# A change to a kernel

A Trainium2 kernel in raw Bass. Each change is traced through the code before it is run; then its result is given, and at the end why.

## The inputs

The reference program's inputs, by name, type and shape:

~~~text
x: float32 [4, 1024, 512]
cond_2048: float32 [4, 1024]
cond_1024: float32 [4, 512]
L0_cond_norm1_g: float32 [512]
L0_cond_norm1_b: float32 [512]
L0_cond_norm2_g: float32 [512]
L0_cond_norm2_b: float32 [512]
L0_cond_Wx: float32 [1024, 512]
L0_cond_bx: float32 [1024]
L0_cond_Wz: float32 [1024, 512]
L0_cond_bz: float32 [1024]
L0_cond_Wf: float32 [512, 1024]
L0_cond_bf: float32 [512]
L0_cond_Wada: float32 [1536, 1024]
L0_cond_bada: float32 [1536]
L0_cond_Wc1: float32 [1024, 1024]
L0_cond_bc1: float32 [1024]
L0_cond_Wc2: float32 [1024, 1024]
L0_cond_bc2: float32 [1024]
L0_cond_Wdbc1: float32 [96, 1024]
L0_cond_Wdt1: float32 [1024, 64]
L0_cond_bdt1: float32 [1024]
L0_cond_Alog1: float32 [1024, 16]
L0_cond_Dp1: float32 [1024]
L0_cond_Wdbc2: float32 [96, 1024]
L0_cond_Wdt2: float32 [1024, 64]
L0_cond_bdt2: float32 [1024]
L0_cond_Alog2: float32 [1024, 16]
L0_cond_Dp2: float32 [1024]
~~~

## The kernel

This version passes the check below. Parts that the changes do not touch are left out, as marked.

~~~python
import concourse.bass as bass
from concourse import mybir
from contextlib import ExitStack
fp32 = mybir.dt.float32
ALU = mybir.AluOpType
ACT = mybir.ActivationFunctionType
B, S, D, E, N, R = 4, 1024, 512, 1024, 16, 64
P = 128
TC = 512
NC = B * S // TC
DT = D // P
ET = E // P
KE = E // P
TB = TC // P
NG = 4
GR = N // NG
RD = R + 2 * N
SEGS = 4
HALF = [0, 1, 1, 0]
UPB = SEGS * ET
LOW = -40.0
EPS = 1e-5
PA, PBZ, PBD, PDP, PBX, NP_ = 0, N, N + 1, N + 2, N + 3, N + 4
class Count:
    def __init__(self, b, i, per_b, per_i, c):
        self.b, self.i, self.per_b, self.per_i, self.c = b, i, per_b, per_i, c
    def __add__(self, o):
        if isinstance(o, int):
            return Count(self.b, self.i, self.per_b, self.per_i, self.c + o)
        return Count(self.b, self.i, self.per_b + o.per_b, self.per_i + o.per_i, self.c + o.c)
    def __sub__(self, o):
        return self + o * -1
    def __mul__(self, k):
        return Count(self.b, self.i, self.per_b * k, self.per_i * k, self.c * k)
    __rmul__ = __mul__
    def value(self):
        assert self.c >= 0 and self.per_b >= 0 and self.per_i >= 0
        v = self.c
        if self.per_i:
            v = self.i * self.per_i + v
        if self.per_b:
            v = self.b * self.per_b + v
        return v
def value(x):
    return x if isinstance(x, int) else x.value()
def setup_kernel(nc, t, scratch):
    with ExitStack() as ctx:
        def sb(name, shape):
            return ctx.enter_context(nc.sbuf_tensor(name, shape, fp32))
        def sem(name):
            return ctx.enter_context(nc.semaphore(name))
        gate = t["gate"]
        ident = t["ident"]
        xn2 = sb("xn2", [P, NC * TB, D])
        wada = xn2[:, 0:24, :].rearrange("p a d -> p (a d)").rearrange("p (k m) -> p k m", k=KE)
        wz = sb("wz", [P, KE, D])
        gs = sb("gs", [P, B, 2, D])
        wct = sb("wct", [P, 2, KE, P])
        wcz = sb("wcz", [P, 2, D])
        wczt = sb("wczt", [P, 2, D])
        xin = sb("xin", [P, 2, TB, D])
        xsk = sb("xsk", [P, TB, D])
        wdbc = sb("wdbc", [P, 2, KE, RD])
        wproj = sb("wproj", [P, 2, DT, RD])
        dbo = sb("dbo", [RD, 2, TC])
        bfb = sb("bfb", [P, D])
        par = sb("par", [P, 2, ET, NP_])
# ... lines 68 to 71 left out
        bz = sb("bz", [P, KE])
        dbias = sb("dbias", [RD, 2])
        st = sb("st", [P, TB, 6])
        mv = sb("mv", [P, TB, 2])
        ve = sb("ve", [P, TB])
        rs = sb("rs", [P, TB])
        mhalf = sb("mhalf", [P, TB])
        pad = sb("pad", [P, 1])
        gain = sb("gain", [P, D])
        shift = sb("shift", [P, D])
        ps = [ctx.enter_context(nc.psum_tensor(f"ps{i}", [P, TC], fp32)) for i in range(8)]
        c_in, wada_in, rows_in, fold_in, cols_in = (sem(n) for n in
                                                    ("c_in", "wada_in", "rows_in", "fold_in", "cols_in"))
        wz_in = sem("wz_in")
        wct_in = [sem(f"wct_in{j}") for j in range(2)]
        id_ready, gs_out, gs_in, par_out = (sem(n) for n in ("id_ready", "gs_out", "gs_in", "par_out"))
        cc_step, silu_ready, ada_mm, row_step, par_ready = (sem(n) for n in (
            "cc_step", "silu_ready", "ada_mm", "row_step", "par_ready"))
        gate_ready, fold_mm, wcz_ready, bcz_ready, wczt_mm, wczt_ready = (sem(n) for n in (
            "gate_ready", "fold_mm", "wcz_ready", "bcz_ready", "wczt_mm", "wczt_ready"))
        proj_ready, bias_ready, bias_mm = (sem(n) for n in ("proj_ready", "bias_ready", "bias_mm"))
        wcz_out = [sem(f"wcz_out{j}") for j in range(2)]
        x_in = [sem(f"x_in{j}") for j in range(2)]
        stats_step, ve_ready, rs_ready, gain_ready, n1_ready, x1_ready, xsk_ready, n2_ready, xsk_out = (
            sem(n) for n in ("stats_step", "ve_ready", "rs_ready", "gain_ready", "n1_ready", "x1_ready",
                             "xsk_ready", "n2_ready", "xsk_out"))
        xnt_mm, xnt_ready, dbc_mm, dbo_ready = (sem(n) for n in (
            "xnt_mm", "xnt_ready", "dbc_mm", "dbo_ready"))
        xnt_out = sem("xnt_out")
        dbo_out = [sem(f"dbo_out{j}") for j in range(2)]
        block = ctx.enter_context(nc.Block())
        def xn_tile(c, d):
            return xn2[:, TB * c:TB * (c + 1), d * P:(d + 1) * P]
        NF = 2 * ET
        FA = 4
        FX = NF + 1 - NC
        @block.sync
        def _(sp):
            sp.dma_start(ct[:], t["cT"]).then_inc(c_in, 16)
            def load_small():
                for n, (src, m) in enumerate((("g1", 0), ("b1", 0), ("bada", 0), ("bada", 1))):
                    sp.dma_start(rows[:, n, :], t[src][m * D:(m + 1) * D].partition_broadcast(B)).then_inc(rows_in, 16)
                sp.dma_start(bz[:], t["bz"]).then_inc(fold_in, 16)
                sp.dma_start(wdbc[:], t["wdbcT"]).then_inc(fold_in, 16)
                sp.dma_start(par[:], t["par"]).then_inc(fold_in, 16)
                for n, name in enumerate(("g2", "b2", "bgate")):
                    sp.dma_start(cols[:, n, :], t[name]).then_inc(cols_in, 16)
                sp.dma_start(bfb[:], t["bf"].partition_broadcast(P)).then_inc(cols_in, 16)
            def gain_round_trip():
                sp.wait_ge(row_step, 4)
                sp.dma_start(scratch["gs"], rows[:, 4:6, :]).then_inc(gs_out, 16)
                sp.wait_ge(gs_out, 16)
                sp.dma_start(gs[:].rearrange("p b m d -> p (b m d)"),
                             scratch["gs"].rearrange("b m d -> (b m d)").partition_broadcast(P)).then_inc(gs_in, 16)
            def store_tokens(c):
                sp.wait_ge(xnt_ready, DT * (c + 1))
                for d in range(DT):
                    sp.dma_start(scratch["xn"][c, :, d, :].rearrange("p (j t) -> p j t", j=TB),
                                 xn_tile(c, d)).then_inc(xnt_out, 16)
            for f in range(NF):
                if f >= 2:
                    sp.wait_ge(bias_mm, f - 1)
                sp.dma_start(wct[:, f % 2], t["wcT"][f]).then_inc(wct_in[f % 2], 16)
                if f == 1:
                    load_small()
                if f in (1, 2):
                    half = slice((f - 1) * KE // 2, f * KE // 2)
                    sp.dma_start(wada[:, half, :], t["wadaT"][:, half, :]).then_inc(wada_in, 16)
                if f == FA + 1:
                    gain_round_trip()
                if f >= FX + 1:
                    store_tokens(f - FX - 1)
                if f >= 3:
                    g = f - 3
                    sp.wait_ge(wczt_ready, g + 1)
                    sp.dma_start(scratch["wz"][g], wczt[:, g % 2, :]).then_inc(wcz_out[g % 2], 16)
            for c in range(NF - FX - 1, NC):
                store_tokens(c)
            for g in range(NF - 3, NF):
                sp.wait_ge(wczt_ready, g + 1)
                sp.dma_start(scratch["wz"][g], wczt[:, g % 2, :]).then_inc(wcz_out[g % 2], 16)
            sp.wait_ge(par_ready, 2)
            sp.wait_ge(bcz_ready, NF)
            sp.dma_start(scratch["par"].rearrange("f p n -> p f n"),
                         par[:].rearrange("p a e n -> p (a e) n")).then_inc(par_out, 16)
            for c in range(NC):
                for d in range(2):
                    sp.wait_ge(dbo_ready, 2 * c + d + 1)
                    sp.dma_start(scratch["dl"][d, c], dbo[0:R, d, :]).then_inc(dbo_out[d], 16)
                    sp.dma_start(scratch["bc"][d, c], dbo[R:RD, d, :]).then_inc(dbo_out[d], 16)
            sp.wait_ge(par_out, 16)
            for j in range(2):
                sp.wait_ge(wcz_out[j], 16 * NF // 2)
                sp.wait_ge(dbo_out[j], 32 * NC)
            sp.wait_ge(xnt_out, 16 * DT * NC)
        @block.gpsimd
        def _(pool):
            nc.gpsimd.memset(mhalf[:], -0.5)
            nc.gpsimd.memset(ident[:], 0.0).then_inc(id_ready, 1)
            pool.wait_ge(id_ready, 1)
            nc.gpsimd.affine_select(out=ident[:], in_=ident[:], compare_op=ALU.not_equal, fill=1.0, base=0,
                                    pattern=[[-1, P]], channel_multiplier=1).then_inc(id_ready, 1)
            pool.wait_ge(wada_in, 32)
            for k in range(2):
                pool.dma_start(xin[:, k], t["x"][k]).then_inc(x_in[k], 16)
            pool.wait_ge(gs_in, 16)
            pool.wait_ge(cols_in, 64)
            with pool.Fori(0, NC // 2) as b:
                for k in range(2):
                    c = 2 * b + k
                    for half in range(2):
                        pool.wait_ge(ve_ready, 2 * c + half + 1)
                        nc.gpsimd.tensor_tensor(rs[:], ve[:], mhalf[:], ALU.pow).then_inc(rs_ready, 1)
                    pool.wait_ge(x1_ready, TB * c + TB)
                    pool.wait_ge(xsk_out, 16 * c)
                    for j in range(TB):
                        last = nc.gpsimd.tensor_tensor(xsk[:, j, :], xin[:, k, j, :], bfb[:], ALU.add)
                    last.then_inc(xsk_ready, 1)
                    pool.wait_ge(xsk_ready, c + 1)
                    pool.dma_start(scratch["xs"][c], xsk[:]).then_inc(xsk_out, 16)
                    pool.wait_ge(n2_ready, TB * (c + 1))
                    pool.dma_start(xin[:, k], t["x"][c + 2]).then_inc(x_in[k], 16)
            for k in range(2):
                pool.wait_ge(x_in[k], 16 * (NC // 2 + 1))
            pool.wait_ge(xsk_out, 16 * NC)
        @block.scalar
        def _(act):
            act.dma_start(wz[:], t["Wz"]).then_inc(wz_in, 16)
            nc.scalar.preload_act_table_set("natural_log_exp_and_others")
            act.wait_ge(cc_step, 1)
            nc.scalar.activation(cc[:], cc[:], ACT.Exp, scale=-1.0).then_inc(cc_step, 1)
            act.wait_ge(cc_step, 2)
            nc.scalar.activation(cc[:], cc[:], ACT.Ln, bias=1.0).then_inc(cc_step, 1)
            act.wait_ge(cc_step, 3)
            nc.scalar.activation(cc[:], cc[:], ACT.Exp, scale=-1.0).then_inc(cc_step, 1)
            act.wait_ge(fold_in, 48)
            nc.scalar.activation(par[:, :, :, PA:PA + N].rearrange("p a e n -> p (a e) n"),
                                 par[:, :, :, PA:PA + N].rearrange("p a e n -> p (a e) n"),
                                 ACT.Exp).then_inc(par_ready, 1)
            act.wait_ge(cols_in, 64)
            def transposed_tokens(c):
                for d in range(DT):
                    act.wait_ge(xnt_mm, DT * c + d + 1)
                    nc.scalar.activation(xn_tile(c, d), ps[7][:].rearrange("p (j t) -> p j t", j=TB), ACT.Identity,
                                         scale=cols[:, 0, d:d + 1], bias=cols[:, 1, d:d + 1]).then_inc(xnt_ready, 1)
            for f in range(NF + 1):
                if f >= FX:
                    transposed_tokens(f - FX)
                if f < NF:
                    act.wait_ge(fold_mm, f + 1)
                    if f >= 2:
                        act.wait_ge(wczt_mm, f - 1)
                    nc.scalar.activation(wcz[:, f % 2, :], ps[f % 2][:], ACT.Copy).then_inc(wcz_ready, 1)
                    act.wait_ge(bias_mm, f + 1)
                    bcz = par[:, f // ET, f % ET, PBZ:PBZ + 1]
                    nc.scalar.activation(bcz, ps[4][:, f:f + 1], ACT.Identity, bias=bcz).then_inc(bcz_ready, 1)
                if f >= 1:
                    act.wait_ge(wczt_mm, f)
                    if f >= 3:
                        act.wait_ge(wcz_out[(f - 1) % 2], 16 * ((f - 1) // 2))
                    nc.scalar.activation(wczt[:, (f - 1) % 2, :], ps[2 + (f - 1) % 2][:], ACT.Copy).then_inc(wczt_ready, 1)
        @block.vector
        def _(dve):
            dve.wait_ge(c_in, 16)
            nc.vector.tensor_scalar(cc[:], ct[:], LOW, None, ALU.max).then_inc(cc_step, 1)
            dve.wait_ge(cc_step, 4)
            nc.vector.tensor_tensor(ct[:], ct[:], cc[:], ALU.mult).then_inc(silu_ready, 1)
            dve.wait_ge(par_ready, 1)
            nc.vector.tensor_scalar(par[:, :, :, PA:PA + N].rearrange("p a e n -> p (a e) n"),
                                    par[:, :, :, PA:PA + N].rearrange("p a e n -> p (a e) n"),
                                    -1.0, None, ALU.mult).then_inc(par_ready, 1)
            dve.wait_ge(ada_mm, 3)
            dve.wait_ge(rows_in, 64)
            nc.vector.scalar_tensor_tensor(out=rows[:, 3, :], in0=ps[7][0:B, :], scalar=1.0, in1=rows[:, 3, :],
                                           op0=ALU.add, op1=ALU.add).then_inc(row_step, 1)
            nc.vector.tensor_tensor(rows[:, 2, :], ps[6][0:B, :], rows[:, 2, :], ALU.add).then_inc(row_step, 1)
            dve.wait_ge(row_step, 2)
            nc.vector.tensor_tensor(rows[:, 4, :], rows[:, 0, :], rows[:, 3, :], ALU.mult)
            nc.vector.tensor_tensor(rows[:, 1, :], rows[:, 1, :], rows[:, 3, :], ALU.mult).then_inc(row_step, 1)
            dve.wait_ge(row_step, 3)
            nc.vector.tensor_tensor(rows[:, 5, :], rows[:, 1, :], rows[:, 2, :], ALU.add).then_inc(row_step, 1)
            dve.wait_ge(cols_in, 64)
            for d in range(DT):
                nc.vector.tensor_scalar(gate[:, :, d], ps[4][:, NF + d * B:NF + (d + 1) * B], cols[:, 2, d:d + 1], None,
                                        ALU.add).then_inc(gate_ready, 1)
            dve.wait_ge(gs_in, 16)
            def normalise(c, b, k):
                for half in range(2):
                    for j in range(TB):
                        if half == 0 and j == 0:
                            dve.wait_ge(x_in[k], 16 * (b + 1))
                        if half == 1:
                            dve.wait_ge(x1_ready, TB * c + j + 1)
                        nc.vector.bn_stats(st[:, j, :], xin[:, k, j, :]).then_inc(stats_step, 1)
                    dve.wait_ge(stats_step, 16 * c + 8 * half + TB)
                    nc.vector.memset(pad[:], 0.0)
                    for j in range(TB):
                        nc.vector.bn_aggr(mv[:, j, :], st[:, j, :]).then_inc(stats_step, 1)
                    dve.wait_ge(stats_step, 16 * c + 8 * half + 8)
                    nc.vector.tensor_scalar(ve[:], mv[:, :, 1], EPS, None, ALU.add).then_inc(ve_ready, 1)
                    if half == 0:
                        for j in range(TB):
                            nc.vector.scalar_tensor_tensor(out=xin[:, k, j, :], in0=xin[:, k, j, :], scalar=mv[:, j, 0:1],
                                                           in1=gain[:], op0=ALU.subtract, op1=ALU.mult).then_inc(n1_ready, 1)
                        dve.wait_ge(rs_ready, 2 * c + 1)
                        for j in range(TB):
                            dve.wait_ge(n1_ready, TB * c + j + 1)
                            nc.vector.scalar_tensor_tensor(out=xin[:, k, j, :], in0=xin[:, k, j, :], scalar=rs[:, j:j + 1],
                                                           in1=shift[:], op0=ALU.mult, op1=ALU.add).then_inc(x1_ready, 1)
                    else:
                        dve.wait_ge(rs_ready, 2 * c + 2)
                        for j in range(TB):
                            nc.vector.tensor_scalar(xn2[:, bass.ds(TB * c + j, 1), :], xin[:, k, j, :], mv[:, j, 0:1],
                                                    rs[:, j:j + 1], ALU.subtract, ALU.mult).then_inc(n2_ready, 1)
            with dve.Fori(0, NC // 2) as b:
                nc.vector.tensor_copy(gain[:], gs[:, bass.ds(b, 1), 0, :])
                nc.vector.tensor_copy(shift[:], gs[:, bass.ds(b, 1), 1, :]).then_inc(gain_ready, 1)
                dve.wait_ge(gain_ready, b + 1)
                for k in range(2):
                    normalise(2 * b + k, b, k)
            for d in range(2):
                dve.wait_ge(wczt_mm, ET * (d + 1))
                nc.vector.tensor_copy(wproj[:, d].rearrange("p a r -> p (a r)"), ps[5 + d][:, 0:DT * RD]).then_inc(proj_ready, 1)
            for d in range(2):
                nc.vector.tensor_copy(dbias[:, d:d + 1], ps[5 + d][0:RD, DT * RD:DT * RD + 1]).then_inc(bias_ready, 1)
            dve.wait_ge(bias_ready, 2)
            for c in range(NC):
                for d in range(2):
                    dve.wait_ge(dbc_mm, 2 * c + d + 1)
                    if c >= 1:
                        dve.wait_ge(dbo_out[d], 32 * c)
                    nc.vector.tensor_scalar(dbo[:, d, :], ps[d][0:RD, :], dbias[:, d:d + 1], None,
                                            ALU.add).then_inc(dbo_ready, 1)
        @block.tensor
        def _(pe):
            def modulate():
                pe.wait_ge(silu_ready, 1)
                pe.wait_ge(wada_in, 32)
                pe.wait_ge(bcz_ready, FA)
                for d in range(DT):
                    for k in range(KE):
                        last = nc.tensor.matmul(ps[4][:, NF + d * B:NF + (d + 1) * B],
                                                wada[:, k, 2 * D + d * P:2 * D + (d + 1) * P],
                                                ct[:, k * B:(k + 1) * B], start=(k == 0), stop=(k == KE - 1),
                                                skip_group_check=True)
                last.then_inc(ada_mm, 1)
                for m in range(2):
                    for k in range(KE):
                        last = nc.tensor.matmul(ps[6 + m][0:B, :], ct[:, k * B:(k + 1) * B], wada[:, k, m * D:(m + 1) * D],
                                                start=(k == 0), stop=(k == KE - 1))
                    last.then_inc(ada_mm, 1)
            def transposed(f):
                d, e = f // ET, f % ET
                pe.wait_ge(wcz_ready, f + 1)
                if f >= 2:
                    pe.wait_ge(wczt_ready, f - 1)
                for k in range(DT):
                    last = nc.tensor.matmul(ps[2 + f % 2][:, k * P:(k + 1) * P], wcz[:, f % 2, k * P:(k + 1) * P],
                                            ident[:], start=True, stop=True, is_transpose=True)
                for k in range(DT):
                    nc.tensor.matmul(ps[5 + d][:, k * RD:(k + 1) * RD], wcz[:, f % 2, k * P:(k + 1) * P],
                                     wdbc[:, d, e, :], start=(e == 0 and k == 0), stop=(e == ET - 1),
                                     skip_group_check=True)
                pe.wait_ge(bcz_ready, f + 1)
                last = nc.tensor.matmul(ps[5 + d][0:RD, DT * RD:DT * RD + 1], wdbc[:, d, e, :],
                                        par[:, d, e, PBZ:PBZ + 1], start=False, stop=(e == ET - 1),
                                        skip_group_check=True)
                last.then_inc(wczt_mm, 1)
            def transpose_tokens(c, d):
                pe.wait_ge(n2_ready, TB * (c + 1))
                if c + d > 0:
                    pe.wait_ge(xnt_ready, DT * c + d)
                for j in range(TB):
                    last = nc.tensor.matmul(ps[7][:, j * P:(j + 1) * P], xn2[:, TB * c + j, d * P:(d + 1) * P],
                                            ident[:], start=True, stop=True, is_transpose=True)
                last.then_inc(xnt_mm, 1)
            pe.wait_ge(wz_in, 16)
            pe.wait_ge(id_ready, 2)
            for f in range(NF + 1):
                if f == FA:
                    modulate()
                if f < NF:
                    pe.wait_ge(wct_in[f % 2], 16 * (f // 2 + 1))
                    if f >= 2:
                        pe.wait_ge(wcz_ready, f - 1)
                for k in range(KE):
                    if f < NF:
                        last = nc.tensor.matmul(ps[f % 2][:], wct[:, f % 2, k, :], wz[:, k, :],
                                                start=(k == 0), stop=(k == KE - 1))
                        if k == KE - 1:
                            last.then_inc(fold_mm, 1)
                    if f >= FX and k % 2 == 1:
                        transpose_tokens(f - FX, k // 2)
                if f >= 1:
                    transposed(f - 1)
                if f == FA:
                    pe.wait_ge(gate_ready, DT)
                    pe.wait_ge(row_step, 2)
                if f == 0:
                    pe.wait_ge(fold_in, 48)
                if f < NF:
                    for k in range(KE):
                        last = nc.tensor.matmul(ps[4][:, f:f + 1], wct[:, f % 2, k, :], bz[:, k:k + 1],
                                                start=(k == 0), stop=(k == KE - 1), skip_group_check=True)
                    last.then_inc(bias_mm, 1)
            pe.wait_ge(wcz_ready, NF)
            pe.wait_ge(proj_ready, 2)
            pe.wait_ge(xnt_ready, DT * NC)
            for c in range(NC):
                for d in range(2):
                    if c >= 1:
                        pe.wait_ge(dbo_ready, 2 * (c - 1) + d + 1)
                    for k in range(DT):
                        last = nc.tensor.matmul(ps[d][0:RD, :], wproj[:, d, k, :], xn_tile(c, k),
                                                start=(k == 0), stop=(k == DT - 1))
                    last.then_inc(dbc_mm, 1)
def ssm_kernel(nc, t, scratch):
    with ExitStack() as ctx:
        def sb(name, shape):
            return ctx.enter_context(nc.sbuf_tensor(name, shape, fp32))
        def sem(name):
            return ctx.enter_context(nc.semaphore(name))
        gate, ident = t["gate"], t["ident"]
        bcb = sb("bcb", [P, 2, GR, NG, TC])
        decay = sb("decay", [P, 2, NG, TC])
        state = sb("state", [P, GR, NG, TC])
        xn = sb("xn", [P, 2, DT, TC])
        dl = sb("dl", [R, 2, TC])
        wzs = sb("wzs", [P, 2, D])
        wdt = sb("wdt", [R, 2, P])
        wtail = sb("wtail", [P, 2, D])
# ... lines 403 to 412 left out
        yps = [ctx.enter_context(nc.psum_tensor(f"yps{j}", [P, TC], fp32)) for j in range(2)]
        zps = ctx.enter_context(nc.psum_tensor("zps", [P, TC], fp32))
        dps = ctx.enter_context(nc.psum_tensor("dps", [P, TC], fp32))
        ops = [ctx.enter_context(nc.psum_tensor(f"ops{d}", [P, TC], fp32)) for d in range(DT)]
        unit_in, tail_in, xn_in, ym_in, ym_out = ([sem(f"{n}{j}") for j in range(2)] for n in (
            "unit_in", "tail_in", "xn_in", "ym_in", "ym_out"))
        b_in = [sem(f"b_in{g}") for g in range(GR)]
        c_in = [sem(f"c_in{g}") for g in range(GR)]
        xskip_in, res_in, res_out = sem("xskip_in"), sem("res_in"), sem("res_out")
        z_mm, d_mm, group_done, tr_mm, tail_mm, init_mm = (sem(n) for n in (
            "z_mm", "d_mm", "group_done", "tr_mm", "tail_mm", "init_mm"))
        u_ready, d_read, soft_step, soft_ready, ud_ready, decay_ready, mx_ready, sig_step, sig_ready = (
            sem(n) for n in ("u_ready", "d_read", "soft_step", "soft_ready", "ud_ready", "decay_ready",
                             "mx_ready", "sig_step", "sig_ready"))
        delta_ready, du_ready, scanned, prod_ready, y_read, clamp_ready, act_ready, y_ready, res_ready = (
            sem(n) for n in ("delta_ready", "du_ready", "scanned", "prod_ready", "y_read",
                             "clamp_ready", "act_ready", "y_ready", "res_ready"))
        carried, saved, dbu_ready = sem("carried"), sem("saved"), sem("dbu_ready")
        block = ctx.enter_context(nc.Block())
        def done(count):
            return value(count + 1)
        class Unit:
            def __init__(self, b, db, s, i, n, final=False):
                def count(per_b, per_i, c):
                    return Count(b, i, per_b, per_i if n in (1, 2) else 0, c + db * per_b)
# ... lines 438 to 462 left out
        def units(eng, unit):
            def rest(b, final):
                for s in range(SEGS):
                    if s > 0:
                        unit(Unit(b, 0, s, None, 0, final))
                    with eng.Fori(0, (ET - 2) // 2) as i:
                        unit(Unit(b, 0, s, i, 1, final))
                        unit(Unit(b, 0, s, i, 2, final))
                    unit(Unit(b, 0, s, None, ET - 1, final))
            unit(Unit(0, 0, 0, None, 0))
            with eng.Fori(0, B - 1) as b:
                rest(b, False)
                unit(Unit(b, 1, 0, None, 0))
            rest(B - 1, True)
            return Unit(B - 1, 0, SEGS - 1, None, ET - 1, True)
        @block.sync
        def _(sp):
            for s in (res_out, *ym_out):
                sp.sem_inc(s, 16)
            def row(count):
                v = value(count)
                return v if isinstance(v, int) else sp.snap(v)
            def load_weights(j, tile):
                sp.dma_start(wzs[:, j, :], scratch["wz"][tile]).then_inc(unit_in[j], 16)
                sp.dma_start(wdt[:, j, :], t["wdtT"][tile]).then_inc(unit_in[j], 16)
            def load_parameters(j, tile):
                sp.dma_start(par[:, j, :], scratch["par"][tile]).then_inc(unit_in[j], 16)
            def load_tokens(chunk, s):
                sp.dma_start(xn[:, s % 2], scratch["xn"][chunk]).then_inc(xn_in[s % 2], 16)
                sp.dma_start(dl[:, s % 2, :], scratch["dl"][s // 2, chunk]).then_inc(xn_in[s % 2], 16)
            def load_row_group(which, chunk, s, g):
                rows = scratch["bc"][s // 2, chunk, N * which + NG * g:N * which + NG * (g + 1), :]
                sp.dma_start(bcb[:, which, g].rearrange("p n t -> p (n t)"),
                             rows.rearrange("n t -> (n t)").partition_broadcast(P)
                             ).then_inc((b_in, c_in)[which][g], 16)
# ... lines 498 to 503 left out
            def reload_rows(which, g, q, chunk, s):
                sp.wait_ge((dbu_ready, prod_ready)[which], value(GR * q + g + 1))
                load_row_group(which, chunk, s, g)
            def unit(x):
# ... lines 508 to 522 left out
                if x.first:
# ... lines 524 to 529 left out
                    if x.backward:
                        sp.wait_ge(init_mm, done(x.w))
                        sp.dma_start(xskip[:], scratch["xs"][chunk]).then_inc(xskip_in, 16)
                if x.last and x.s == 3:
                    store_result(row(x.b * 2 + HALF[2]), x.w)
# ... lines 535 to 537 left out
                if x.prev_forward:
                    sp.wait_ge(act_ready, stored)
                    sp.dma_start(scratch["ym"][HALF[x.prev_s], prev_tile],
                                 ym[:, 1 - x.j]).then_inc(ym_out[1 - x.j], 16)
                if x.backward:
# ... lines 543 to 546 left out
                    else:
                        sp.wait_ge(y_ready, done(x.v - 1))
                    sp.dma_start(ym[:, x.j], scratch["ym"][HALF[x.s], tile]).then_inc(ym_in[x.j], 16)
                if x.first and x.s == 0 and x.has_prev:
                    store_result(before, x.w)
# ... lines 552 to 554 left out
            def store_result(chunk, segments):
                sp.wait_ge(res_ready, done(DT * segments))
                sp.dma_start(t["out"][chunk], res[:]).then_inc(res_out, 16)
# ... lines 558 to 560 left out
            for j in range(2):
                sp.wait_ge(ym_out[j], 16 * (ET * B + 1))
        @block.tensor
        def _(pe):
            pe.sem_inc(group_done, GR)
            for s in (tail_mm, init_mm, tr_mm):
                pe.sem_inc(s, 1)
            def delta_product(j, s, q, qs, b_seg):
                pe.wait_ge(unit_in[j], value(48 * (qs + 1)))
                pe.wait_ge(xn_in[s % 2], value(32 * (b_seg + 1)))
                pe.wait_ge(d_read, done(q))
                nc.tensor.matmul(dps[:], wdt[:, j, :], dl[:, s % 2, :], start=True, stop=True).then_inc(d_mm, 1)
            def z_product(j, s):
                for k in range(DT):
                    last = nc.tensor.matmul(zps[:], wzs[:, j, k * P:(k + 1) * P], xn[:, s % 2, k, :],
                                            start=(k == 0), stop=(k == DT - 1))
                last.then_inc(z_mm, 1)
            def transpose_y(j, q):
                pe.wait_ge(y_read, value(q + 3))
                for k in range(TB):
                    last = nc.tensor.matmul(zps[:, k * P:(k + 1) * P], ym[:, j, 0, k * P:(k + 1) * P], ident[:],
                                            start=True, stop=True, is_transpose=True)
                last.then_inc(tr_mm, 1)
            def project(j, v, qs, stop):
                pe.wait_ge(tail_in[j], value(16 * (qs + 1)))
                pe.wait_ge(y_ready, done(v + 1))
                for d in range(DT):
                    last = nc.tensor.matmul(ops[d][:], wtail[:, j, d * P:(d + 1) * P], ygate[:, j, :],
                                            start=False, stop=stop, skip_group_check=True)
                last.then_inc(tail_mm, 1)
            def transpose_group(j, q, g):
                pe.wait_ge(prod_ready, value(GR * q + g + 1))
                for n in range(NG):
                    for k in range(TB):
                        last = nc.tensor.matmul(yps[j][:, k * P:(k + 1) * P], state[:, g, n, k * P:(k + 1) * P],
                                                ident[:], start=False, stop=(g == GR - 1 and n == NG - 1),
                                                is_transpose=True, skip_group_check=True)
                last.then_inc(group_done, 1)
            def unit(x):
# ... lines 600 to 611 left out
                for g in range(GR):
                    if g == 0:
                        pe.wait_ge(ud_ready, value(x.q + 1))
                        pe.wait_ge(y_read, value(x.q + 1))
                        for k in range(TB):
                            nc.tensor.matmul(yps[x.j][:, k * P:(k + 1) * P], ud[:, x.j, k * P:(k + 1) * P], ident[:],
                                             start=(k == 0), stop=False, is_transpose=True, skip_group_check=True)
                    if g == 0 and x.has_next and (x.prev_backward or not x.backward):
# ... lines 620 to 647 left out
        def _(act):
            nc.scalar.preload_act_table_set("natural_log_exp_and_others")
            for s in (d_read, u_ready, decay_ready, mx_ready):
                act.sem_inc(s, 1)
            def start_delta(j, q, qs):
                act.wait_ge(unit_in[j], value(48 * (qs + 1)))
                act.wait_ge(d_mm, value(q + 1))
                nc.scalar.activation(soft[:], dps[:], ACT.Abs, bias=par[:, j, PBD:PBD + 1]).then_inc(soft_step, 1)
                nc.scalar.activation(delta[:, j, :], dps[:], ACT.Relu, bias=par[:, j, PBD:PBD + 1]).then_inc(d_read, 1)
                act.wait_ge(soft_step, value(2 * q + 1))
                nc.scalar.activation(soft[:], soft[:], ACT.Exp, scale=-1.0).then_inc(soft_step, 1)
                act.wait_ge(soft_step, value(2 * q + 2))
                nc.scalar.activation(soft[:], soft[:], ACT.Ln, bias=1.0).then_inc(soft_ready, 1)
            def read_z(j, q):
                act.wait_ge(z_mm, value(q + 1))
                nc.scalar.activation(u[:, j, :], zps[:], ACT.Identity, bias=par[:, j, PBZ:PBZ + 1]).then_inc(u_ready, 1)
                act.wait_ge(u_ready, done(q + 1))
                if q != 0:
                    act.wait_ge(group_done, value(GR * q))
                nc.scalar.activation(ud[:, j, :], u[:, j, :], ACT.Copy, scale=par[:, j, PDP:PDP + 1]).then_inc(ud_ready, 1)
            def unit(x):
                for g in range(GR):
                    if g == 0:
                        act.wait_ge(delta_ready, value(x.q + 1))
                    act.wait_ge(scanned, value(GR * x.q + g + 1))
                    for n in range(NG):
                        m = NG * g + n
                        last = nc.scalar.activation(decay[:, g % 2, n, :], delta[:, x.j, :], ACT.Exp,
                                                    scale=par[:, x.j, PA + m:PA + m + 1])
                    last.then_inc(decay_ready, 1)
                    if g == 1 and x.has_next:
                        act.wait_ge(decay_ready, done(GR * x.q))
                        start_delta(1 - x.j, x.q + 1, x.next_qs)
                    if g == 2 and x.has_next:
                        read_z(1 - x.j, x.q + 1)
                    if g == 2 and x.prev_forward:
                        if x.prev_s == 0:
                            act.wait_ge(y_ready, done(2 * ET * x.b))
                        act.wait_ge(ym_out[1 - x.j], value(16 * (x.prev_qs - x.b * ET + 1)))
                        act.wait_ge(group_done, value(GR * (x.q + 1)))
                        act.wait_ge(y_read, value(x.q + 1))
                        nc.scalar.activation(ym[:, 1 - x.j, 0, :], yps[1 - x.j][:], ACT.Copy).then_inc(y_read, 1)
                    if g == 3 and x.prev_forward:
                        act.wait_ge(clamp_ready, value(x.f))
                        nc.scalar.activation(sig[:], sig[:], ACT.Exp, scale=-1.0).then_inc(sig_step, 1)
                        act.wait_ge(sig_step, value(2 * x.f - 1))
                        nc.scalar.activation(sig[:], sig[:], ACT.Ln, bias=1.0).then_inc(sig_step, 1)
                        act.wait_ge(sig_step, value(2 * x.f))
                        nc.scalar.activation(sig[:], sig[:], ACT.Exp, scale=-1.0).then_inc(sig_ready, 1)
                if not x.backward:
                    act.wait_ge(tail_mm, done(x.q + 1))
                    act.wait_ge(act_ready, done(x.f))
                    nc.scalar.activation(mx[:], zps[:], ACT.Identity, bias=par[:, x.j, PBX:PBX + 1]).then_inc(mx_ready, 1)
            start_delta(0, 0, 0)
            read_z(0, 0)
            units(act, unit)
        @block.gpsimd
        def _(pool):
            def unit(x):
                for g in range(GR):
                    if g == 0:
                        pool.wait_ge(delta_ready, value(x.q + 1))
                        pool.wait_ge(u_ready, done(x.q + 1))
                        nc.gpsimd.tensor_tensor(du[:, x.j, :], delta[:, x.j, :], u[:, x.j, :], ALU.mult).then_inc(du_ready, 1)
                        pool.wait_ge(du_ready, value(x.q + 1))
                    pool.wait_ge(b_in[g], value(16 * (x.b * SEGS + x.s + 1)))
                    pool.wait_ge(group_done, value(GR * x.q + g + 1))
                    nc.gpsimd.tensor_tensor(state[:, g], bcb[:, 0, g],
                                            du[:, x.j:x.j + 1, :].broadcast_to([P, NG, TC]),
                                            ALU.mult).then_inc(dbu_ready, 1)
            units(pool, unit)
        @block.vector
        def _(dve):
# ... lines 721 to 724 left out
            def finish_delta(j, q):
                dve.wait_ge(soft_ready, value(q + 1))
                nc.vector.tensor_tensor(delta[:, j, :], delta[:, j, :], soft[:], ALU.add).then_inc(delta_ready, 1)
            def sum_y(j, q, qs, b):
                dve.wait_ge(group_done, value(GR * (q + 2)))
                dve.wait_ge(ym_in[j], value(16 * (qs - b * ET - ET + 1)))
                dve.wait_ge(y_read, value(q + 2))
                nc.vector.tensor_tensor(ym[:, j, 0, :], yps[j][:], ym[:, j, 0, :], ALU.add).then_inc(y_read, 1)
            def gate_y(j, v, tails):
                dve.wait_ge(tr_mm, done(v + 1))
                dve.wait_ge(tail_mm, done(tails))
                nc.vector.tensor_tensor(ygate[:, j, :], zps[:], ym[:, j, 1, :], ALU.mult).then_inc(y_ready, 1)
            def results(b, w, tails):
                dve.wait_ge(tail_mm, done(tails))
                dve.wait_ge(res_in, value(16 * (w + 1)))
                for d in range(DT):
                    nc.vector.scalar_tensor_tensor(out=res[:, d, :], in0=ops[d][:], scalar=gate[:, bass.ds(value(b), 1), d],
                                                   in1=res[:, d, :], op0=ALU.mult, op1=ALU.add).then_inc(res_ready, 1)
            def unit(x):
                step = -1 if x.backward else 1
                second = x.s % 2 == 1
                firsts = x.direction * ET + x.tile
                def scan(g, n):
                    m = NG * g + n
                    h = state[:, g, n, ::step]
                    return nc.vector.tensor_tensor_scan(h, decay[:, g % 2, n, ::step], h,
                                                        first_state[:, x.j, m:m + 1] if second else 0.0,
                                                        ALU.mult, ALU.add)
                def save_carry(g):
                    edge = 0 if x.backward else TC - 1
                    dve.wait_ge(scanned, value(GR * x.q + g + 3))
                    if x.first and g == 0:
                        dve.wait_ge(carried, done(ET * x.direction))
                    nc.vector.tensor_copy(carry[:, bass.ds(value(x.tile * N + NG * g), NG)],
                                          state[:, g, :, edge]).then_inc(saved, 1)
                def product(g):
                    dve.wait_ge(c_in[g], value(16 * (x.b * SEGS + x.s + 1)))
                    dve.wait_ge(scanned, value(GR * x.q + g + 3))
                    if not second:
                        dve.wait_ge(saved, value(firsts * GR + g + 1))
                    nc.vector.tensor_tensor(state[:, g], state[:, g], bcb[:, 1, g], ALU.mult).then_inc(prod_ready, 1)
                if second:
                    dve.wait_ge(carried, done(firsts + 1))
                for g in range(GR):
# ... lines 769 to 776 left out
                    if g == 0 and x.prev_forward:
                        dve.wait_ge(mx_ready, done(x.f))
                        dve.wait_ge(act_ready, done(x.f - 1))
                        nc.vector.tensor_scalar(sig[:], mx[:], LOW, None, ALU.max).then_inc(clamp_ready, 1)
                    if g == 1 and x.prev_backward:
                        sum_y(1 - x.j, x.q - 1, x.prev_qs, x.prev_b)
# ... lines 783 to 810 left out
def build(nc, t):
    with ExitStack() as ctx:
        scratch = {
            "gs": nc.dram_tensor("gs_s", (B, 2, D), fp32).ap(),
            "wz": nc.dram_tensor("wz_s", (2 * ET, P, D), fp32).ap(),
            "par": nc.dram_tensor("par_s", (2 * ET, P, NP_), fp32).ap(),
            "xn": nc.dram_tensor("xn_s", (NC, P, DT, TC), fp32).ap(),
            "dl": nc.dram_tensor("dl_s", (2, NC, R, TC), fp32).ap(),
            "bc": nc.dram_tensor("bc_s", (2, NC, 2 * N, TC), fp32).ap(),
            "xs": nc.dram_tensor("xs_s", (NC, P, TB, D), fp32).ap(),
            "ym": nc.dram_tensor("ym_s", (2, ET, P, 2, TC), fp32).ap(),
        }
        t["gate"] = ctx.enter_context(nc.sbuf_tensor("gate", [P, B, DT], fp32))
        t["ident"] = ctx.enter_context(nc.sbuf_tensor("ident", [P, P], fp32))
        setup_kernel(nc, t, scratch)
        ssm_kernel(nc, t, scratch)
def kernel(**inputs):
# ... lines 828 to 831 left out
    def tiles(m):
        return m.reshape(m.shape[0] // P, P, *m.shape[1:]).swapaxes(0, 1)
# ... lines 834 to 857 left out
    for name, v in arrays.items():
        v = np.ascontiguousarray(v)
        feed[f"in_{name}"] = v
        t[name] = nc.dram_tensor(f"in_{name}", v.shape, mybir.dt.from_np(v.dtype), kind="ExternalInput").ap()
    t["out"] = nc.dram_tensor("out_t", (NC, P, DT, TC), fp32, kind="ExternalOutput").ap()
# ... lines 863 to 866 left out
~~~

## The check

Each version is built for the chip and then run in the instruction-level simulator with its race detector on. The run must end, and the outputs must be finite and agree with the reference within bounds. A version can fail by a data race, a semaphore race, a deadlock, NaN or inf, wrong values, a read of memory that it has not written, or a refusal by the build. The simulator fills memory that was never written with NaN and refuses most reads of bytes that still belong to an earlier tile.

## Change 1, to the kernel above

~~~diff
--- before.py
+++ after.py
@@ -89,21 +89,22 @@
             "cc_step", "silu_ready", "ada_mm", "row_step", "par_ready"))
         gate_ready, fold_mm, wcz_ready, bcz_ready, wczt_mm, wczt_ready = (sem(n) for n in (
             "gate_ready", "fold_mm", "wcz_ready", "bcz_ready", "wczt_mm", "wczt_ready"))
-        proj_ready, bias_ready, bias_mm = (sem(n) for n in ("proj_ready", "bias_ready", "bias_mm"))
+        bias_mm = sem("bias_mm")
         wcz_out = [sem(f"wcz_out{j}") for j in range(2)]
         x_in = [sem(f"x_in{j}") for j in range(2)]
         stats_step, ve_ready, rs_ready, gain_ready, n1_ready, x1_ready, xsk_ready, n2_ready, xsk_out = (
             sem(n) for n in ("stats_step", "ve_ready", "rs_ready", "gain_ready", "n1_ready", "x1_ready",
                              "xsk_ready", "n2_ready", "xsk_out"))
-        xnt_mm, xnt_ready, dbc_mm, dbo_ready = (sem(n) for n in (
-            "xnt_mm", "xnt_ready", "dbc_mm", "dbo_ready"))
+        xnt_mm, xnt_ready = sem("xnt_mm"), sem("xnt_ready")
+        dbc_mm, dbo_ready, proj_ready = ([sem(f"{n}{d}") for d in range(2)] for n in (
+            "dbc_mm", "dbo_ready", "proj_ready"))
         xnt_out = sem("xnt_out")
         dbo_out = [sem(f"dbo_out{j}") for j in range(2)]
         block = ctx.enter_context(nc.Block())
         def xn_tile(c, d):
             return xn2[:, TB * c:TB * (c + 1), d * P:(d + 1) * P]
         NF = 2 * ET
-        FA = 4
+        FA = 5
         FX = NF + 1 - NC
         @block.sync
         def _(sp):
@@ -128,6 +129,13 @@
                 for d in range(DT):
                     sp.dma_start(scratch["xn"][c, :, d, :].rearrange("p (j t) -> p j t", j=TB),
                                  xn_tile(c, d)).then_inc(xnt_out, 16)
+            def store_folded(g):
+                sp.wait_ge(wczt_ready, g + 1)
+                sp.dma_start(scratch["wz"][g], wczt[:, g % 2, :]).then_inc(wcz_out[g % 2], 16)
+            def store_projection(d, c):
+                sp.wait_ge(dbo_ready[d], c + 1)
+                sp.dma_start(scratch["dl"][d, c], dbo[0:R, d, :]).then_inc(dbo_out[d], 16)
+                sp.dma_start(scratch["bc"][d, c], dbo[R:RD, d, :]).then_inc(dbo_out[d], 16)
             for f in range(NF):
                 if f >= 2:
                     sp.wait_ge(bias_mm, f - 1)
@@ -141,24 +149,21 @@
                     gain_round_trip()
                 if f >= FX + 1:
                     store_tokens(f - FX - 1)
+                    store_projection(0, f - FX - 1)
                 if f >= 3:
-                    g = f - 3
-                    sp.wait_ge(wczt_ready, g + 1)
-                    sp.dma_start(scratch["wz"][g], wczt[:, g % 2, :]).then_inc(wcz_out[g % 2], 16)
+                    store_folded(f - 3)
+            store_folded(NF - 3)
             for c in range(NF - FX - 1, NC):
                 store_tokens(c)
-            for g in range(NF - 3, NF):
-                sp.wait_ge(wczt_ready, g + 1)
-                sp.dma_start(scratch["wz"][g], wczt[:, g % 2, :]).then_inc(wcz_out[g % 2], 16)
+                store_projection(0, c)
+            for g in range(NF - 2, NF):
+                store_folded(g)
             sp.wait_ge(par_ready, 2)
             sp.wait_ge(bcz_ready, NF)
             sp.dma_start(scratch["par"].rearrange("f p n -> p f n"),
                          par[:].rearrange("p a e n -> p (a e) n")).then_inc(par_out, 16)
             for c in range(NC):
-                for d in range(2):
-                    sp.wait_ge(dbo_ready, 2 * c + d + 1)
-                    sp.dma_start(scratch["dl"][d, c], dbo[0:R, d, :]).then_inc(dbo_out[d], 16)
-                    sp.dma_start(scratch["bc"][d, c], dbo[R:RD, d, :]).then_inc(dbo_out[d], 16)
+                store_projection(1, c)
             sp.wait_ge(par_out, 16)
             for j in range(2):
                 sp.wait_ge(wcz_out[j], 16 * NF // 2)
@@ -183,12 +188,12 @@
                         pool.wait_ge(ve_ready, 2 * c + half + 1)
                         nc.gpsimd.tensor_tensor(rs[:], ve[:], mhalf[:], ALU.pow).then_inc(rs_ready, 1)
                     pool.wait_ge(x1_ready, TB * c + TB)
-                    pool.wait_ge(xsk_out, 16 * c)
                     for j in range(TB):
                         last = nc.gpsimd.tensor_tensor(xsk[:, j, :], xin[:, k, j, :], bfb[:], ALU.add)
                     last.then_inc(xsk_ready, 1)
                     pool.wait_ge(xsk_ready, c + 1)
                     pool.dma_start(scratch["xs"][c], xsk[:]).then_inc(xsk_out, 16)
+                    pool.wait_ge(xsk_out, 16 * c + 16)
                     pool.wait_ge(n2_ready, TB * (c + 1))
                     pool.dma_start(xin[:, k], t["x"][c + 2]).then_inc(x_in[k], 16)
             for k in range(2):
@@ -230,6 +235,19 @@
                     if f >= 3:
                         act.wait_ge(wcz_out[(f - 1) % 2], 16 * ((f - 1) // 2))
                     nc.scalar.activation(wczt[:, (f - 1) % 2, :], ps[2 + (f - 1) % 2][:], ACT.Copy).then_inc(wczt_ready, 1)
+                if f == ET:
+                    nc.scalar.activation(wproj[:, 0].rearrange("p a r -> p (a r)"), ps[5][:, 0:DT * RD],
+                                         ACT.Copy).then_inc(proj_ready[0], 1)
+                    nc.scalar.activation(dbias[:, 0:1], ps[5][0:RD, DT * RD:DT * RD + 1],
+                                         ACT.Copy).then_inc(proj_ready[0], 1)
+                    act.wait_ge(proj_ready[0], 2)
+                if f >= FX:
+                    c = f - FX
+                    act.wait_ge(dbc_mm[0], c + 1)
+                    if c >= 1:
+                        act.wait_ge(dbo_out[0], 32 * c)
+                    nc.scalar.activation(dbo[:, 0, :], ps[5][0:RD, :], ACT.Identity,
+                                         bias=dbias[:, 0:1]).then_inc(dbo_ready[0], 1)
         @block.vector
         def _(dve):
             dve.wait_ge(c_in, 16)
@@ -289,19 +307,16 @@
                 dve.wait_ge(gain_ready, b + 1)
                 for k in range(2):
                     normalise(2 * b + k, b, k)
-            for d in range(2):
-                dve.wait_ge(wczt_mm, ET * (d + 1))
-                nc.vector.tensor_copy(wproj[:, d].rearrange("p a r -> p (a r)"), ps[5 + d][:, 0:DT * RD]).then_inc(proj_ready, 1)
-            for d in range(2):
-                nc.vector.tensor_copy(dbias[:, d:d + 1], ps[5 + d][0:RD, DT * RD:DT * RD + 1]).then_inc(bias_ready, 1)
-            dve.wait_ge(bias_ready, 2)
+            dve.wait_ge(wczt_mm, NF)
+            nc.vector.tensor_copy(wproj[:, 1].rearrange("p a r -> p (a r)"), ps[6][:, 0:DT * RD]).then_inc(proj_ready[1], 1)
+            nc.vector.tensor_copy(dbias[:, 1:2], ps[6][0:RD, DT * RD:DT * RD + 1]).then_inc(proj_ready[1], 1)
+            dve.wait_ge(proj_ready[1], 2)
             for c in range(NC):
-                for d in range(2):
-                    dve.wait_ge(dbc_mm, 2 * c + d + 1)
-                    if c >= 1:
-                        dve.wait_ge(dbo_out[d], 32 * c)
-                    nc.vector.tensor_scalar(dbo[:, d, :], ps[d][0:RD, :], dbias[:, d:d + 1], None,
-                                            ALU.add).then_inc(dbo_ready, 1)
+                dve.wait_ge(dbc_mm[1], c + 1)
+                if c >= 1:
+                    dve.wait_ge(dbo_out[1], 32 * c)
+                nc.vector.tensor_scalar(dbo[:, 1, :], ps[c % 2][0:RD, :], dbias[:, 1:2], None,
+                                        ALU.add).then_inc(dbo_ready[1], 1)
         @block.tensor
         def _(pe):
             def modulate():
@@ -345,6 +360,11 @@
                     last = nc.tensor.matmul(ps[7][:, j * P:(j + 1) * P], xn2[:, TB * c + j, d * P:(d + 1) * P],
                                             ident[:], start=True, stop=True, is_transpose=True)
                 last.then_inc(xnt_mm, 1)
+            def project(d, c, bank):
+                for k in range(DT):
+                    last = nc.tensor.matmul(bank[0:RD, :], wproj[:, d, k, :], xn_tile(c, k),
+                                            start=(k == 0), stop=(k == DT - 1))
+                last.then_inc(dbc_mm[d], 1)
             pe.wait_ge(wz_in, 16)
             pe.wait_ge(id_ready, 2)
             for f in range(NF + 1):
@@ -374,17 +394,19 @@
                         last = nc.tensor.matmul(ps[4][:, f:f + 1], wct[:, f % 2, k, :], bz[:, k:k + 1],
                                                 start=(k == 0), stop=(k == KE - 1), skip_group_check=True)
                     last.then_inc(bias_mm, 1)
+                if f >= FX:
+                    c = f - FX
+                    pe.wait_ge(proj_ready[0], 2)
+                    pe.wait_ge(xnt_ready, DT * (c + 1))
+                    if c >= 1:
+                        pe.wait_ge(dbo_ready[0], c)
+                    project(0, c, ps[5])
             pe.wait_ge(wcz_ready, NF)
-            pe.wait_ge(proj_ready, 2)
-            pe.wait_ge(xnt_ready, DT * NC)
+            pe.wait_ge(proj_ready[1], 2)
             for c in range(NC):
-                for d in range(2):
-                    if c >= 1:
-                        pe.wait_ge(dbo_ready, 2 * (c - 1) + d + 1)
-                    for k in range(DT):
-                        last = nc.tensor.matmul(ps[d][0:RD, :], wproj[:, d, k, :], xn_tile(c, k),
-                                                start=(k == 0), stop=(k == DT - 1))
-                    last.then_inc(dbc_mm, 1)
+                if c >= 2:
+                    pe.wait_ge(dbo_ready[1], c - 1)
+                project(1, c, ps[c % 2])
 def ssm_kernel(nc, t, scratch):
     with ExitStack() as ctx:
         def sb(name, shape):
~~~

### Trace

1. The diff, hunk by hunk. Sizes: NC=8, ET=8, NF=16, FX=9, KE=8, DT=TB=4, RD=96, DT*RD=384.
   - Semaphores: `bias_ready` goes; `dbc_mm`, `dbo_ready`, `proj_ready` become pairs.
   - `FA` goes from 4 to 5, moving `modulate()` and `gain_round_trip()`.
   - sync: `store_folded`, `store_projection`; direction 0 is stored inside the f loop and, for c=6 and 7, right after it, direction 1 at the end.
   - gpsimd: the `xsk_out` wait moves behind its DMA.
   - scalar: at f=8 it drains `ps[5]` to `wproj[:, 0]` and `dbias[:, 0:1]`; from f=9 it writes `dbo[:, 0, :]` from `ps[5]`.
   - vector: only direction 1, from `ps[6]`, then `ps[c % 2]`.
   - tensor: `project(0, c, ps[5])` at the end of trips 9..16; `project(1, c, ps[c % 2])` afterwards.

2. Semaphore names. The old four become six, so setup holds 48 of the 256 on the core, of which some are reserved. The printed uses of `proj_ready`, `dbc_mm` and `dbo_ready` are all indexed, and no printed use of `bias_ready` remains. Lines 68 to 71 are left out; the visible `cols`, `rows`, `cc`, `ct` come from there and are not altered.

3. `FA = 5`: does `modulate()` write `ps[4]` while ScalarE still reads it? `pe.wait_ge(bcz_ready, FA)` asks for 5. Before trip 5 the bias groups f=0..4 are issued, so five reads of `ps[4][:, f:f + 1]` exist, and all five are over. VectorE then reads columns 16..31 for the gate. Trip 5 waits `gate_ready` 4 and `row_step` 2 before its bias matmul touches bank 4 again. The `start` flags there clear bits of completed groups only. Closed by `pe.wait_ge(bcz_ready, FA)` for ScalarE's reads and by `pe.wait_ge(gate_ready, DT)` for VectorE's.

4. `FA`: can the later round trip stall sync? At f=6 sync first waits `bias_mm` 5 (trip 4), loads `wct[0]`, then waits `row_step` 4. That needs `ada_mm` 3 from trip 5, where `modulate()` is first. It needs `bcz_ready` 5, i.e. ScalarE trip 4's first half. Scalar trip 3 needs `wcz_out[0]` 16, which is g=0, issued by sync at f=3. Nothing there needs sync at f=6. `wada` aliases `xn2`, and VectorE writes `xn2` only after `dve.wait_ge(ada_mm, 3)`. Banks 6 and 7 are released by `row_step` 2, whose two increments follow both reads. The next user of bank 6 is `transposed(8)` at trip 9. No stall.

5. The drain of `ps[5]`. Is the accumulation complete at scalar f=8? `transposed(7)` runs in PE trip 8 and its last matmul, into column 384, carries `wczt_mm` to 8. ScalarE has just executed `act.wait_ge(wczt_mm, f)` with f=8. The Trainium skill on TensorE says matmuls complete in program order, so the earlier 384 columns are in as well. Copies cover columns 0..383 and 384 for partitions 0..95, all written. PE trip 9's `transposed(8)` goes to `ps[6]`, so no engine shares bank 5. ScalarE reads PSUM and writes fp32 SBUF, which is legal.

6. First reuse of bank 5: PE trip 9, `project(0, 0, ps[5])`. `pe.wait_ge(proj_ready[0], 2)` means both copies have ended, covering `wproj` as a read and bank 5 as a write. `pe.wait_ge(xnt_ready, DT * (c + 1))` is 4, so all four `xn_tile(0, k)` are written. `start=(k == 0)` overwrites the old sums. For `dbias`, ScalarE waits on its own count, `act.wait_ge(proj_ready[0], 2)`, so the same-engine read is ordered.

7. Trips of that cycle, looking for a circular wait among PE, ScalarE and sync.
   - f=9: sync loads `wct[9]` after `bias_mm` 8 and stores g=6 on `wczt_ready` 7 (scalar trip 7). ScalarE runs tokens 0 in step with PE's transposes, wcz, bcz, then waits `wczt_mm` 9 and `wcz_out[0]` 64 (g=0,2,4,6), then `dbc_mm[0]` 1. PE issues `transposed(8)`, bias 9 and the projection without needing scalar's later half: it asks `wczt_ready` 7, `bcz_ready` 9, `xnt_ready` 4. Then `dbo_ready[0]` is 1.
   - f=10: sync waits `bias_mm` 9, loads `wct[10]` first, then tokens 0, then `dbo_ready[0]` 1 (scalar trip 9), then g=7. Scalar trip 10 wants `wcz_out[1]` 64, that is g=1,3,5,7: g=7 comes behind a store needing only scalar trip 9. `dbo_out[0]` 32 is also issued by then. PE wants `dbo_ready[0]` 1 before rewriting bank 5.
   - f=15: sync stores tokens 5, projection 5 (`dbo_ready[0]` 6, scalar trip 14) and g=12. Scalar trip 15 wants `wcz_out[0]` 112 = seven even g up to 12: present. `dbo_out[0]` 192 = six chunks: present.
   
8. The tail is the suspicious place: scalar trip 16 wants `wcz_out[1]` 112, thus g=13. Would sync sit on chunk 7's projection before storing it? `store_folded(NF - 3)` stands directly after the loop, waits `wczt_ready` 14 (scalar trip 14), and precedes the c=6,7 stores. Then projection 6 wants `dbo_ready[0]` 7 from scalar trip 15; trip 16 wants `dbo_out[0]` 224, met by that store. Projection 7 follows with `dbo_ready[0]` 8. Finally g=14 and g=15 want 15 and 16. The cycle is open at that line.

9. Writes to `dbo[:, 0, :]`: two DMAs per chunk add 32. The wait of 32*c equals everything issued up to then, since chunk c's store waits for `dbo_ready[0]` c+1. The warning in the Trainium skill on DMA about two transfers sharing a semaphore does not bite, because the full total is awaited. `wcz_out` behaves likewise: store g+2 needs a count raised only after the wait on g.

10. Direction 1. VectorE waits `wczt_mm` 16, so `ps[6]` has ended; it copies columns 0..384 and waits `proj_ready[1]` 2 before `dbias[:, 1:2]` is used. The removed `wczt_mm` 8 wait belonged to direction 0. On PE, banks 0 and 1 last held folds read by ScalarE: `pe.wait_ge(wcz_ready, NF)`. The dropped `xnt_ready` 32 wait: trip 16 already executed it with c=7. For c=2 `dbo_ready[1]` 1 frees bank 0; for c=7, 6 means chunk 5 was read from bank 1. VectorE reads chunk c only at `dbc_mm[1]` c+1. `dbo_out[1]` 32*c guards the slot, and `store_projection(1, c)` advances it.

11. gpsimd: `pool.wait_ge(xsk_out, 16 * c + 16)` after the DMA is stronger than the former wait; the next trip's adds find `xsk` free, and the DMA depends on nothing later. `n2_ready` still guards the refill of `xin`. VectorE's normalise does not wait on any of PE's trips after the modulation.

12. End of setup: `dbo_out[j]` 256, `wcz_out[j]` 128 and `xnt_out` 512 totals are unchanged, so the second kernel's reads of `scratch["dl"]` and `scratch["bc"]` have complete data. ScalarE adds the bias by `Identity` with a [96,1] pointer, the same sum as before.

13. Weighing: no open race, cycle or unwritten read emerged. The riskiest new access is the reuse of `ps[5]` by `project(0, 0, ps[5])`, closed by `pe.wait_ge(proj_ready[0], 2)`; the riskiest ordering is sync's tail, closed by `store_folded(NF - 3)` ahead of the token stores. The version is expected to pass.

Verdict before the run: it passes the check (chance of passing: 90 in 100).

### Result

The version passed the check.

## Why change 1 passed

A near version deadlocked:

~~~text
DeadlockException: Deadlock detected!
simulate(): machine quiescent with 42 timeline(s) still parked — deadlock:
  core 0 I-1631: parked on SemWait { wait: SyncWait { sync_type: semaphore, id: 142, ant_name: Some("dbo_ready1"), wait_mode: sem_ge_imm, wait_value: Some(2), wait_reg: None }, receive_overhead_ns: 29 }
  core 0 I-1669: parked on SemWait { wait: SyncWait { sync_type: semaphore, id: 96, ant_name: Some("barrier_Pool_Activation_PE_DVE_SP_gather"), wait_mode: sem_ge_imm, wait_value: Some(4), wait_reg: None }, receive_overhead_ns: 8 }
[cut]
~~~

From that version to this one:

~~~diff
--- before.py
+++ after.py
@@ -130,4 +130,7 @@
                     sp.dma_start(scratch["xn"][c, :, d, :].rearrange("p (j t) -> p j t", j=TB),
                                  xn_tile(c, d)).then_inc(xnt_out, 16)
+            def store_folded(g):
+                sp.wait_ge(wczt_ready, g + 1)
+                sp.dma_start(scratch["wz"][g], wczt[:, g % 2, :]).then_inc(wcz_out[g % 2], 16)
             def store_projection(d, c):
                 sp.wait_ge(dbo_ready[d], c + 1)
@@ -149,13 +152,11 @@
                     store_projection(0, f - FX - 1)
                 if f >= 3:
-                    g = f - 3
-                    sp.wait_ge(wczt_ready, g + 1)
-                    sp.dma_start(scratch["wz"][g], wczt[:, g % 2, :]).then_inc(wcz_out[g % 2], 16)
+                    store_folded(f - 3)
+            store_folded(NF - 3)
             for c in range(NF - FX - 1, NC):
                 store_tokens(c)
                 store_projection(0, c)
-            for g in range(NF - 3, NF):
-                sp.wait_ge(wczt_ready, g + 1)
-                sp.dma_start(scratch["wz"][g], wczt[:, g % 2, :]).then_inc(wcz_out[g % 2], 16)
+            for g in range(NF - 2, NF):
+                store_folded(g)
             sp.wait_ge(par_ready, 2)
             sp.wait_ge(bcz_ready, NF)
~~~

The weakest place is sync's tail. In trip 16 ScalarE executes `act.wait_ge(wcz_out[(f - 1) % 2], 16 * ((f - 1) // 2))`, which is `wcz_out[1]` at 112: the seven stores of odd g up to 13. Only after that, and after the `dbc_mm[0]` wait, does it write chunk 7 and raise `dbo_ready[0]` to 8. `store_folded(NF - 3)` issues g=13 right behind the f loop. It needs only `wczt_ready` 14, from ScalarE trip 14.

The near version ran `store_projection(0, c)` for c=6 and 7 first and stored g=13 afterwards. Sync then waits for `dbo_ready[0]` 8 while ScalarE waits for the g=13 store: a cycle.

The printed part of the message names neither wait, but its park on `dbo_ready1` at 2 fits as a consequence. Sync never reaches `store_projection(1, 0)`, so VectorE stops at `dbo_out[1]` 32 with `dbo_ready[1]` at 1. I-1631 is therefore likely PE's c=3 wait, `pe.wait_ge(dbo_ready[1], c - 1)`.

The deciding rule comes from the code: an engine's stream runs in order, so a store that another engine awaits must precede any wait on that engine's later work.

The trace in hindsight. The forecast was right. Step 8 decided it: it names `wcz_out[1]` 112, g=13 and the placement of `store_folded(NF - 3)`, the very lines in which the near version differs. Its counts hold on recounting: `wczt_ready` 14 from trip 14, `dbo_ready[0]` 7 from trip 15, `dbo_out[0]` 224 for seven chunks. Step 7's trips 9, 10 and 15 and step 10's bank reuse also recount correctly. No deciding step rested on left-out lines; step 2 sets lines 68 to 71 aside. For the simulator, the pass settles the doubts about `ps[5]` reuse, the later modulation and the two-chunk bank rotation. A run on a chip is not run.

To carry over. When stores move into or behind a software-pipelined loop, take the last trip's waits on each other engine and check that the store meeting each wait is issued before the storing engine waits on that trip's own output.
